# A change to a kernel

A Trainium2 kernel in raw Bass for eight cores. Each change is traced through the code before it is run; then its result is given, and at the end why.

## The inputs

The reference program's inputs, by name, type and shape, before any split over the cores:

~~~text
L0_attn_x: float32 [4, 4096, 2048]
L0_attn_Wq: float32 [2048, 2048]
L0_attn_bq: float32 [2048]
L0_attn_Wk: float32 [2048, 2048]
L0_attn_bk: float32 [2048]
L0_attn_Wv: float32 [2048, 2048]
L0_attn_bv: float32 [2048]
L0_attn_Wo: float32 [2048, 2048]
L0_attn_bo: float32 [2048]
L0_ffn_ln_w: float32 [2048]
L0_ffn_ln_b: float32 [2048]
L0_ffn_W1: float32 [8192, 2048]
L0_ffn_b1: float32 [8192]
L0_ffn_W2: float32 [2048, 8192]
L0_ffn_b2: float32 [2048]
~~~

## The kernel

This version passes the check below. Parts that the changes do not touch are left out, as marked.

~~~python
import math
import numpy as np
import concourse.bass as bass
import concourse.mybir as mybir
F32 = mybir.dt.float32
BF16 = mybir.dt.bfloat16
I32 = mybir.dt.int32
I16 = mybir.dt.int16
I8 = mybir.dt.int8
AF = mybir.ActivationFunctionType
ALU = mybir.AluOpType
AX = mybir.AxisListType
B, S, E, H, D = 4, 4096, 2048, 16, 128
F1 = 8192
T = 2048
KT = E // 128
INVSQ = 1.0 / math.sqrt(D)
EPS = 1e-5
QCLAMP = 2.0 ** -40
EXPMASK = 0x7F800000
INVBASE = 254 << 23
EXPMASK16 = 0x7F80
INVBASE16 = 254 << 7
MAGIC = 12582912.0
RSQ_SEED = 0x5F3759DF
SQ_SEED = 0x1FBD1DF5
GUARD = 1.06
UNITS = ([("V", 0, 0), ("V", 1, 0), ("K", 0, 0), ("Q", 0, 0), ("V", 2, 0), ("K", 1, 0), ("Q", 1, 0),
          ("K", 2, 0), ("Q", 2, 0), ("K", 3, 0), ("Q", 3, 0), ("V", 3, 0)]
         + [("V", 0, 1), ("K", 0, 1), ("K", 1, 1), ("V", 1, 1), ("K", 2, 1), ("K", 3, 1), ("V", 2, 1), ("V", 3, 1)])
PERIODS = [(u, b) for b in range(4) for u in (0, 1)]
for _u in range(2, len(UNITS)):
    PERIODS += [(_u, b) for b in (range(4) if UNITS[_u][2] == 0 else range(4, 8))]
NP_ = len(PERIODS)
NE = 4 * NP_
USLOT = [0, 1, 2] + [k % 2 for k in range(len(UNITS) - 3)]
UUSE = [sum(1 for w in range(u) if USLOT[w] == USLOT[u]) for u in range(len(UNITS))]
ULAST = [max(p for p in range(NP_) if PERIODS[p][0] == u) for u in range(len(UNITS))]
NQ = 128
def period_of(kind, g, b):
    u = UNITS.index((kind, g, 0 if b < 4 else 1))
    return PERIODS.index((u, b))
def pe_order():
    tiles = {}
    for p, (u, b) in enumerate(PERIODS):
        if u == 0:
            tiles[("before", p)] = range(4 * b, 4 * b + 4)
        if u == 4:
            tiles[("after", p)] = [16 + 2 * b, 17 + 2 * b]
        if u == 11:
            tiles[("after", p)] = [24 + 2 * b, 25 + 2 * b]
    due = None
    for p, (u, b) in enumerate(PERIODS):
        for i in tiles.get(("before", p), ()):
            yield ("T", i)
        for s in range(4):
            yield ("E", 4 * p + s)
            if s == 1 and due is not None:
                yield ("N", due)
                due = None
        if UNITS[u][0] != "V":
            due = p
        for i in tiles.get(("after", p), ()):
            yield ("T", i)
ORDER = list(pe_order())
QAFTER = {}
def _spread():
    slack, done = 0.0, 0
    first = 4 * ULAST[2] + 3
    for n, (what, i) in enumerate(ORDER):
        if what == "E":
            slack += 3.5 - (0.0 if UNITS[PERIODS[i // 4][0]][0] == "V" else 2.4)
            if i < first:
                slack = 0.0
        elif what == "T":
            slack -= 5.0
        elif what == "N":
            slack -= 0.7
        if slack >= 9.3:
            QAFTER[n] = 1
            done += 1
            slack -= 9.3
    return done
QA = _spread()
NC_, ND_ = 14, (9, 5, 4)
NB_ = NQ - QA - NC_ - sum(ND_)
QB = QA + NB_
assert QB % 2 == 0 and QB >= 64
VW = 130
XSLOT = [i % 4 if i < 16 else i % 2 for i in range(32)]
XUSE = [sum(1 for w in range(i) if XSLOT[w] == XSLOT[i]) for i in range(32)]
XPREV = [max([w for w in range(i) if XSLOT[w] == XSLOT[i]], default=None) for i in range(32)]
LASTQ = max(u for u in range(12) if UNITS[u][0] != "V")
def b_chunk(gq):
    return (gq + 1) * NB_ // 64 > gq * NB_ // 64
F1_ORDER = [("F1", 0, 0), ("F1", 0, 1), ("F1", 1, 0), ("F2", 0), ("F1", 1, 1), ("F1", 2, 0), ("F2", 1),
            ("F1", 2, 1), ("F1", 3, 0), ("F2", 2), ("F1", 3, 1), ("F2", 3)]
HALVES = [x[1:] for x in F1_ORDER if x[0] == "F1"]
# ... lines 99 to 101 left out
GSLOT = {(0, 0): 0, (0, 1): 1, (1, 0): 2, (1, 1): 0, (2, 0): 1, (2, 1): 2, (3, 0): 0, (3, 1): 1}
def build():
    nc = bass.Bass("TRN2", target_bir_lowering=False)
    sems = {}
    def sem(name):
        if name not in sems:
            sems[name] = nc.alloc_semaphore(name)
        return sems[name]
    def din(name, shape, dtype=F32):
        return nc.dram_tensor(name, shape, dtype, kind="ExternalInput").ap()
# ... lines 112 to 130 left out
    outT = nc.dram_tensor("outT", [KT, 128, T], F32, kind="ExternalOutput").ap()
    def dtmp(name, shape, dtype):
        return nc.dram_tensor(name, shape, dtype, kind="Internal").ap()
    k_t = dtmp("k_t", [H, 128, S], BF16)
    q_t = dtmp("q_t", [H, 128, T], BF16)
    v_h = dtmp("v_h", [H, 128, 32 * VW], BF16)
    xn_h = dtmp("xn_h", [T, E], BF16)
    xnT_h = dtmp("xnT_h", [KT, 128, T], BF16)
    xlq_h = dtmp("xlq_h", [T, E], BF16)
    w1q = dtmp("w1q", [64, 128, KT * 128], BF16)
# ... lines 141 to 145 left out
    def const(name, shape, dtype):
        size = int(np.prod(shape[1:])) * (2 if dtype in (BF16, I16) else 4)
        t = nc.alloc_sbuf_tensor_at(name, shape, dtype, offset=top[0])
        top[0] += (size + 31) // 32 * 32
        return t
    ident = const("ident", [128, 128], BF16)
    ones = const("ones", [128, 128], BF16)
    bq_s = const("bq_s", [128, H], F32)
    bk_s = const("bk_s", [128, H], F32)
# ... lines 155 to 158 left out
    boe = const("boe", [128, KT], F32)
# ... lines 160 to 168 left out
    pam = const("pam", [128, 128], BF16)
# ... lines 170 to 172 left out
    KB = 1024
    def at(name, shape, dtype, kb):
        return nc.alloc_sbuf_tensor_at(name, shape, dtype, offset=R0 + int(kb * KB))
    xnt = at("xnt", [128, 6, KT, 512], BF16, 0)
# ... lines 177 to 182 left out
    xnb = at("xnb", [128, 2, E], BF16, 168)
    stage = at("stage", [128, 2, 4, 4 * VW], BF16, 176)
    sq = at("sq", [128, 4, 512], BF16, 184.125)
# ... lines 186 to 202 left out
    lnb = at("lnb", [128, E], F32, 196)
    qout2 = at("qout2", [128, 32, 128], BF16, 152)
    xtt = at("xtt", [128, 4, 512], F32, 168)
    acs = at("acs", [128, 2, 512], F32, 176)
    gsl = [at(f"g_{i}", [128, 32, 512], BF16, 32 * i) for i in range(3)]
    xlt = [at("xlt_a", [128, KT, 512], BF16, 96), at("xlt_b", [128, KT, 512], BF16, 168)]
    w1t = at("w1t", [128, 6, KT, 128], BF16, 112)
    w2t = at("w2t", [128, 4, 32, 128], BF16, 136)
    g1 = at("g1", [128, 2, 2, 512], BF16, 184)
    xft = at("xft", [128, 2, 512], BF16, 188)
# ... lines 213 to 216 left out
    psum = nc.alloc_psum_tensor("psum", [128, 8, 512], F32)
    def bk(i):
        return psum[:, i, :]
    def av_part(s):
        return psum[:, 4 + 2 * s:6 + 2 * s, 0:2 * VW].rearrange("p b (j c) -> p b j c", c=VW)
    def at_part(s):
        return psum[:, 4 + 2 * s:6 + 2 * s, 384:512].bitcast(BF16)
    def tp_half(n):
        return psum[:, 5 + n % 2, :].bitcast(BF16)
    def v_evict_count(e):
        a = sum(1 for x in range(e + 1) if UNITS[PERIODS[x // 4][0]][0] == "V")
        return a, e + 1 - a
    EV = [v_evict_count(e) for e in range(NE)]
    def is_v(e):
        return UNITS[PERIODS[e // 4][0]][0] == "V"
    def wait_evicted(eng, e):
        if is_v(e):
            eng.wait_ge(sem("s_vev"), EV[e][0])
        else:
            eng.wait_ge(sem("v_rope"), EV[e][1])
    def wait_stored(eng, p):
        eng.wait_ge(sem(f"st_done{p % 2}"), 16 * (p // 2 + 1))
    NORMS = [i for what, i in ORDER if what == "N"]
    NCOL = {}
    for p in range(NP_):
        kind, g, _ = UNITS[PERIODS[p][0]]
# ... lines 243 to 246 left out
    def bcast_mid(a2d, n, m):
        return bass.AP(a2d.tensor, a2d.offset, [a2d.ap[0], [0, n], [1, m]])
    def bcast_in(a2d, n, m):
        return bass.AP(a2d.tensor, a2d.offset, [a2d.ap[0], [1, n], [0, m]])
    def chunk_src(c):
        src = w1h if c < 64 else w2h
        c = c % 64
        return src[c // 2, :, (c % 2) * 2048:(c % 2 + 1) * 2048]
    NQK = sum(1 for e in range(NE) if not is_v(e))
    with nc.Block() as blk:
        @blk.gpsimd
        def _(g):
            g.memset(ones[:], 1.0).then_inc(sem("g_ones"), 1)
            g.dma_start(ident[:], eye).then_inc(sem("c_id"), 16)
            def load_unit(u):
                kind, grp, _ = UNITS[u]
                src = {"V": wv_u, "K": wk_u, "Q": wq_u}[kind]
                s = USLOT[u]
                for k4 in range(4):
                    g.dma_start(wsl[s][:, 4 * k4:4 * k4 + 4, :],
                                src[grp, :, k4 * 2048:(k4 + 1) * 2048]).then_inc(sem(f"w_ld{s}"), 16)
            load_unit(0)
            for dst, src, name in ((bq_s, bqT, "c_bq"), (bk_s, bkT, "c_bk"), (bv_s, bvT, "c_bv"),
                                   (bo_s, boT, "c_bo"), (b1_s, b1T, "c_b1"), (b2_s, b2T, "c_b2")):
                g.dma_start(dst[:], src).then_inc(sem(name), 16)
            g.wait_ge(sem("s_xn"), 2)
            load_unit(1)
            g.wait_ge(sem("s_xn"), 6)
            load_unit(2)
            g.dma_start(cosb[:], cosT[:, 0:T]).then_inc(sem("c_cos"), 16)
            g.dma_start(ssb[:], ssT[:, 0:T]).then_inc(sem("c_ss"), 16)
            def rope_sum(e, nr):
                p = e // 4
                g.wait_ge(sem("v_rope"), nr + 1)
                if e % 4 == 0 and p >= 2:
                    wait_stored(g, p - 2)
                g.tensor_tensor(stage[:, p % 2, e % 4, 0:512], t1[:, nr % 2, :], t2[:, nr % 2, :],
                                ALU.add).then_inc(sem("v_st"), 1)
            after = {}
            for u in range(3, len(UNITS)):
# ... lines 287 to 294 left out
                    g.wait_ge(sem("t_e"), e + 1)
# ... lines 296 to 305 left out
                    g.wait_ge(sem("s_sq"), NQK)
                    g.dma_start(nall[:].rearrange("p a b -> p (a b)"), nsrc).then_inc(sem("nm_ld"), 16)
            def load_wo(wu):
                for k4 in range(4):
                    g.dma_start(wos[wu % 2][:, 4 * k4:4 * k4 + 4, :],
                                wo_u[wu, :, k4 * 2048:(k4 + 1) * 2048]).then_inc(sem(f"wo_ld{wu % 2}"), 16)
            g.wait_ge(sem("t_e"), NE)
# ... lines 313 to 315 left out
            def load_q(c):
                if c >= NQ:
                    return
                g.dma_start(qin[:, c % 2, :], chunk_src(c)).then_inc(sem(f"q_ldp{c % 2}"), 16)
            def after_q(c):
                g.wait_ge(sem("v_q"), c + 1)
                if c % 2 == 1:
                    et, gg = divmod(c // 2 - 32, 2)
                    g.dma_start(w2q[et, :, gg * 4096:(gg + 1) * 4096],
                                qout2[:].rearrange("p a b -> p (a b)")).then_inc(sem("q_st2"), 16)
                load_q(c + 2)
# ... lines 327 to 335 left out
            for r in range(64 + 1):
                if r < 64:
                    tb, et = r // 16, r % 16
                    tok = slice(tb * 512, (tb + 1) * 512)
                    if r == 0:
                        for p in range(2):
                            g.wait_ge(sem(f"ac_st{p}"), 16 * 32)
                        g.wait_ge(sem("xnt_st"), 16 * 4)
                    if r >= 2:
                        g.wait_ge(sem("v_out"), r - 1)
                    g.dma_start(xft[:, r % 2, :], xnT_h[et, :, tok]).then_inc(sem(f"xf_ld{r % 2}"), 16)
                    g.dma_start(acl[:, r % 2, :], acc_h[et, :, tok]).then_inc(sem(f"ac_ld{r % 2}"), 16)
                if r >= 1:
                    q = r - 1
# ... lines 350 to 355 left out
        def _(sy):
            def load_x(i):
                if XPREV[i] is not None:
                    sy.wait_ge(sem("s_xn"), XPREV[i] + 1)
                sy.dma_start(xb[XSLOT[i]][:], xs[i * 128:(i + 1) * 128, :]).then_inc(sem(f"x_ld{XSLOT[i]}"), 16)
            def load_q(c):
                if c >= QB + 2:
                    return
                if c < 2:
                    sy.wait_ge(sem("t_e"), 4 * ULAST[2] + 4)
                sy.dma_start(qin[:, c % 2, :], chunk_src(c)).then_inc(sem(f"q_ld{c % 2}"), 16)
            def after_q(c):
                sy.wait_ge(sem("v_q"), c + 1)
                if c % 2 == 1:
                    if c < 64:
                        pair = c // 2
                        for s in range(2):
                            dst = w1q[2 * pair + s].rearrange("(a b) x -> b a x", a=2)
                            src = qout[64 * s:64 * s + 64].rearrange("b (a x) o -> b a (x o)", a=2)
                            sy.dma_start(dst, src).then_inc(sem("q_st"), 16)
                    else:
                        et, gg = divmod(c // 2 - 32, 2)
                        sy.dma_start(w2q[et, :, gg * 4096:(gg + 1) * 4096],
                                     qout[:].rearrange("p a b -> p (a b)")).then_inc(sem("q_st"), 32)
                load_q(c + 2)
# ... lines 381 to 394 left out
            def load_head0():
                sy.wait_ge(sem("s_tp"), 64)
                sy.wait_ge(sem("xn_st0"), 16 * 8)
                sy.wait_ge(sem("xn_st1"), 16 * 8)
                load_head(0)
            for i in range(4):
                load_x(i)
            c = 0
            for n, (what, i) in enumerate(ORDER):
                if what == "T" and i + 4 < 16:
                    load_x(i + 4)
                elif what == "T" and 14 <= i and i + 2 < 32:
                    load_x(i + 2)
# ... lines 408 to 410 left out
                for _ in range(QAFTER.get(n, 0)):
                    after_q(c)
                    c += 1
                if what == "E" and i == 4 * ULAST[17] + 3:
                    load_head0()
            sy.wait_ge(sem("t_e"), NE)
            load_head(1)
            for par in range(2):
                sy.wait_ge(sem(f"st_done{par}"), 16 * (NP_ // 2))
            sy.wait_ge(sem("v_st"), NQK)
            sy.wait_ge(sem("s_sq"), NQK)
            sy.wait_ge(sem("v_cn"), 1)
            def load_p(m):
                if m >= 2:
                    sy.wait_ge(sem("v_prep"), m - 1)
                sy.dma_start(xp[:, m % 2, :], xn_h[m * 128:(m + 1) * 128, :]).then_inc(sem(f"p_ld{m % 2}"), 16)
            load_p(0)
            load_p(1)
            sy.dma_start(lnw[:], lnw_t).then_inc(sem("c_lnw"), 16)
            sy.dma_start(lnb[:], lnb_t).then_inc(sem("c_lnb"), 16)
            for gq in range(64):
# ... lines 432 to 436 left out
                if gq % 4 == 3:
                    m = gq // 4
                    sy.wait_ge(sem("v_prep"), m + 1)
                    sy.dma_start(xlq_h[m * 128:(m + 1) * 128, :], xq[:]).then_inc(sem("xlq_st"), 16)
                    if m + 2 < 16:
                        load_p(m + 2)
            assert c == QB
            def load_xlt(tb):
                if tb == 1:
                    sy.wait_ge(sem("v_c"), 64)
                    sy.wait_ge(sem("ac_st0"), 16 * 32)
                    sy.wait_ge(sem("ac_st1"), 16 * 32)
                if tb >= 2:
                    sy.wait_ge(sem("t_f"), 64 * (tb - 1))
                for kt in range(KT):
                    sy.dma_start(xlt[tb % 2][:, kt, :],
                                 xlq_h[tb * 512:(tb + 1) * 512, kt * 128:(kt + 1) * 128],
                                 transpose=True).then_inc(sem(f"xl_ld{tb % 2}"), 16)
            def load_w1(f):
                t_, a = HALVES[f // 32]
                ot = a * 32 + f % 32
                if f >= 6:
                    sy.wait_ge(sem("t_f"), f - 5)
                sy.dma_start(w1t[:, f % 6].rearrange("p a b -> p (a b)"),
                             w1q[ot]).then_inc(sem(f"w1_ld{f % 6}"), 16)
            def load_w2(m):
                r, a = F2_SEQ[m]
                et = r % 16
                if m >= 4:
                    sy.wait_ge(sem("t_w2"), m - 3)
                sy.dma_start(w2t[:, m % 4].rearrange("p a b -> p (a b)"),
                             w2q[et, :, a * 4096:(a + 1) * 4096]).then_inc(sem(f"w2_ld{m % 4}"), 16)
            def load_xt(n):
                wu, tb, e4 = n // 16, (n // 4) % 4, n % 4
                if n >= 4:
                    sy.wait_ge(sem("v_c"), n - 3)
                sy.dma_start(xtt[:, n % 4, :],
                             xT[wu * 4 + e4, :, tb * 512:(tb + 1) * 512]).then_inc(sem(f"xt_ld{n % 4}"), 16)
            sy.wait_ge(sem("t_p"), 1024)
            sy.wait_ge(sem("v_av"), 64)
            for n in range(4):
                load_xt(n)
            sy.wait_ge(sem("xlq_st"), 16 * 16)
            load_xlt(0)
            sy.wait_ge(sem("q_st"), 32 * (QB // 2))
            for f in range(6):
                load_w1(f)
            for n in range(4, 64):
                load_xt(n)
            load_xlt(1)
            f = m = 0
            for step in F1_ORDER:
                if step[0] == "F1":
                    for _ in range(32):
                        if f >= 6:
                            load_w1(f)
                        f += 1
                else:
                    if step[1] == 0:
                        sy.wait_ge(sem("q_st2"), 16 * ((NQ - QB) // 2))
                    if step[1] + 2 < 4:
                        load_xlt(step[1] + 2)
                    for _ in range(32):
                        load_w2(m)
                        m += 1
        @blk.tensor
        def _(t):
            t.wait_ge(sem("c_id"), 16)
            t.wait_ge(sem("g_ones"), 1)
            ntp = 0
            for what, i in ORDER:
                if what == "T":
                    t.wait_ge(sem("s_xn"), i + 1)
                    for hf in range(2):
                        if ntp >= 2:
                            t.wait_ge(sem("s_tp"), ntp - 1)
                        dst = tp_half(ntp)
                        for k in range(8):
# ... lines 515 to 520 left out
                    t.wait_ge(sem("s_sq"), 4 * (k + 1))
# ... lines 522 to 532 left out
                    t.wait_ge(sem("s_tp"), 2 * (4 * b + 4))
# ... lines 534 to 543 left out
                    mm.then_inc(sem("t_e"), 1)
            for e in range(NE - 5, NE):
                wait_evicted(t, e)
            def back(gq):
                t.wait_ge(sem("v_an"), gq + 1)
                for j in range(4):
                    mm = t.transpose(at_part(gq % 2)[:, j // 2, (j % 2) * 128:(j % 2 + 1) * 128],
                                     an[:, gq % 2, j, :], ident[:])
                mm.then_inc(sem("t_at"), 1)
# ... lines 553 to 584 left out
            def bias_part(wu):
                if wu == 0:
                    t.wait_ge(sem("c_bv"), 16)
                if wu < 2:
                    t.wait_ge(sem("v_av"), 64)
                else:
                    t.wait_ge(sem("v_boe"), wu - 1)
                for e4 in range(4):
                    for kt in range(KT):
                        mm = t.matmul(psum[:, 6 + wu % 2, e4:e4 + 1], wos[wu % 2][:, kt, e4 * 128:(e4 + 1) * 128],
                                      bv_s[:, kt:kt + 1], start=(kt == 0), stop=(kt == KT - 1))
                mm.then_inc(sem("t_bv"), 1)
# ... lines 597 to 621 left out
            RING = [6, 7, 4, 5, 0, 1, 2, 3]
            ev = []
            f = m = 0
            def wait_bank(n):
                if n < 2:
                    t.wait_ge(sem("v_boe"), 3 + n)
                elif n < 8:
                    t.wait_ge(sem("v_c"), 59 + n - 2)
                else:
                    kind, k = ev[n - 8]
                    t.wait_ge(sem("s_e1" if kind == "F1" else "s_e2"), k + 1)
            for step in F1_ORDER:
                if step[0] == "F1":
                    tb = step[1]
                    t.wait_ge(sem(f"xl_ld{tb % 2}"), 256 * (tb // 2 + 1))
                    for _ in range(32):
                        n = len(ev)
                        wait_bank(n)
                        t.wait_ge(sem(f"w1_ld{f % 6}"), 16 * (f // 6 + 1))
                        for kt in range(KT):
                            mm = t.matmul(bk(RING[n % 8]), w1t[:, f % 6, kt, :], xlt[tb % 2][:, kt, :],
                                          start=(kt == 0), stop=(kt == KT - 1))
                        mm.then_inc(sem("t_f"), 1)
                        ev.append(("F1", f))
                        f += 1
                else:
                    tb = step[1]
                    first = len(ev)
                    for r, a in F2_PARTS[tb]:
# ... lines 651 to 656 left out
                        for k in range(32):
                            mm = t.matmul(bk(RING[n % 8]), w2t[:, m % 4, k, :], gsl[GSLOT[(tb, a)]][:, k, :],
                                          start=(a == 0 and k == 0), stop=(a == 1 and k == 31))
                        mm.then_inc(sem("t_w2"), 1)
                        m += 1
        @blk.scalar
        def _(sc):
            def normalize(i):
                sc.wait_ge(sem("v_ln"), i + 1)
                if i >= 2:
                    sc.wait_ge(sem("t_tp"), 2 * (i - 1))
                    if i - 2 < 16:
                        sc.wait_ge(sem(f"xn_st{i % 2}"), 16 * ((i - 2) // 2 + 1))
                sc.activation(xnb[:, i % 2, :], xb[XSLOT[i]][:], AF.Identity,
                              bias=stt[:, i % 2, 7:8], scale=stt[:, i % 2, 4:5]).then_inc(sem("s_xn"), 1)
                if i < 16:
                    sc.wait_ge(sem("s_xn"), i + 1)
                    sc.dma_start(xn_h[i * 128:(i + 1) * 128, :], xnb[:, i % 2, :]).then_inc(sem(f"xn_st{i % 2}"), 16)
            def square(e, k):
                sc.wait_ge(sem("v_st"), k + 1)
                if k % 4 == 0 and k >= 4:
                    sc.wait_ge(sem("t_n"), k // 4)
                p = e // 4
                sc.activation(sq[:, k % 4, :], stage[:, p % 2, e % 4, 0:512], AF.Square).then_inc(sem("s_sq"), 1)
                if e % 4 == 3:
                    kind, grp, _ = UNITS[PERIODS[p][0]]
                    b = PERIODS[p][1]
                    dst = (k_t if kind == "K" else q_t)[4 * grp:4 * grp + 4, :, b * 512:(b + 1) * 512]
                    sc.dma_start(dst.rearrange("h d t -> d h t"),
                                 stage[:, p % 2, :, 0:512]).then_inc(sem(f"st_done{p % 2}"), 16)
            normalize(0)
            normalize(1)
            ntp = nv = nk = non = 0
            late = []
            for what, i in ORDER:
                if what == "T":
                    b = i // 4
                    for hf in range(2):
                        sc.wait_ge(sem("t_tp"), ntp + 1)
                        if b >= 6 and i % 4 == 0 and hf == 0:
                            last = max(p for p in range(NP_) if PERIODS[p][1] == b - 6)
                            sc.wait_ge(sem("t_e"), 4 * last + 4)
                            if b - 6 < 4:
                                sc.wait_ge(sem("xnt_st"), 16 * (b - 5))
                        sc.activation(xnt[:, b % 6, 8 * hf:8 * hf + 8, (i % 4) * 128:(i % 4 + 1) * 128],
                                      tp_half(ntp).rearrange("p (a c) -> p a c", c=128),
                                      AF.Copy).then_inc(sem("s_tp"), 1)
                        ntp += 1
                    if i % 4 == 3 and b < 4:
                        sc.wait_ge(sem("s_tp"), ntp)
                        if b >= 1:
                            sc.wait_ge(sem("xnt_st"), 16 * b)
                        sc.dma_start(xnT_h[:, :, b * 512:(b + 1) * 512].rearrange("a p t -> p a t"),
                                     xnt[:, b, :, :]).then_inc(sem("xnt_st"), 16)
                    if i + 2 < 32:
                        normalize(i + 2)
                elif what == "E":
                    e = i
                    if late:
                        square(late.pop(), nk)
                        nk += 1
                    if is_v(e):
                        p = e // 4
                        sc.wait_ge(sem("t_e"), e + 1)
                        if e % 4 == 0 and p >= 2:
                            wait_stored(sc, p - 2)
# ... lines 723 to 734 left out
                        if e % 4 == 3:
# ... lines 736 to 738 left out
                            sc.dma_start(v_h[4 * grp:4 * grp + 4, :, b * 4 * VW:(b + 1) * 4 * VW].rearrange("h p x -> p h x"),
                                         stage[:, p % 2]).then_inc(sem(f"st_done{p % 2}"), 16)
                    else:
                        late.append(e)
            assert not late
            sc.wait_ge(sem("v_cn"), 1)
            for gp in range(1024):
                h = gp // 64
# ... lines 747 to 749 left out
                sc.activation(pt[:, gp % 6, :], psum[:, 2 * (gp % 2):2 * (gp % 2) + 2, :].rearrange("p a b -> p (a b)"),
                              AF.Exp, bias=cneg[:, h:h + 1], scale=INVSQ).then_inc(sem("s_p"), 1)
            for n in range(64):
                wu, tb, e4 = n // 16, (n // 4) % 4, n % 4
                sc.wait_ge(sem("v_c"), n + 1)
                sc.dma_start(acc_h[wu * 4 + e4, :, tb * 512:(tb + 1) * 512],
                             acs[:, n % 2, :]).then_inc(sem(f"ac_st{n % 2}"), 16)
            RING = [6, 7, 4, 5, 0, 1, 2, 3]
            sc.wait_ge(sem("c_b1"), 16)
            sc.wait_ge(sem("c_b2"), 16)
            n = f = r = 0
            for step in F1_ORDER:
                if step[0] == "F1":
# ... lines 763 to 766 left out
                    for j in range(32):
                        pr = (f // 2) % 2
                        sc.wait_ge(sem("t_f"), f + 1)
                        ot = half[1] * 32 + j
                        sc.activation(g1[:, pr, f % 2, :], bk(RING[n % 8]), AF.Identity,
                                      bias=b1_s[:, ot:ot + 1]).then_inc(sem("s_e1"), 1)
                        f += 1
                        n += 1
                        if j % 2 == 1:
                            if j == 1 and before:
                                sc.wait_ge(sem("t_w2"), 32 * (before[-1][0] + 1))
                            sc.wait_ge(sem("s_e1"), f)
                            sc.activation(gs[:, j - 1:j + 1, :].rearrange("p a t -> p (a t)"),
                                          g1[:, pr].rearrange("p a t -> p (a t)"),
                                          AF.Gelu_apprx_tanh).then_inc(sem("s_g"), 1)
                else:
                    for et in range(16):
# ... lines 784 to 786 left out
                        sc.activation(h2[:, r % 2, :], bk(RING[n % 8]), AF.Identity,
                                      bias=b2_s[:, et:et + 1]).then_inc(sem("s_e2"), 1)
                        r += 1
                        n += 1
        @blk.vector
        def _(v):
            own = [0]
            def mark(ins):
                ins.then_inc(sem("v_own"), 1)
                own[0] += 1
            def mine():
                v.wait_ge(sem("v_own"), own[0])
# ... lines 799 to 814 left out
            def stats(x, k):
                for j in range(4):
                    ins = v.bn_stats(bst[:, k, j, :], x[:, j * 512:(j + 1) * 512])
                mark(ins)
                mine()
                mark(v.bn_aggr(stt[:, k, 0:2], bst[:, k].rearrange("p a b -> p (a b)")))
                mine()
                rstd(stt[:, k], stt[:, k, 1:2])
            def layernorm(i):
                k = i % 2
                v.wait_ge(sem(f"x_ld{XSLOT[i]}"), 16 * (XUSE[i] + 1))
                if i >= 2:
                    v.wait_ge(sem("s_xn"), i - 1)
                stats(xb[XSLOT[i]], k)
                v.scalar_tensor_tensor(stt[:, k, 7:8], stt[:, k, 0:1], -1.0, stt[:, k, 4:5],
                                       ALU.mult, ALU.mult).then_inc(sem("v_ln"), 1)
            def quant(c):
                k = c % 2
                x = qin[:, k, :]
                x3 = x.rearrange("p (j o) -> p j o", o=64)
                if c < QB + 2:
                    v.wait_ge(sem(f"q_ld{k}"), 16 * (c // 2 + 1))
                else:
                    v.wait_ge(sem(f"q_ldp{k}"), 16 * ((c - QB - 2) // 2 + 1))
                mark(v.tensor_reduce(qam[:], x.rearrange("p (j o) -> p o j", o=64), AX.X, ALU.max,
                                     apply_absolute_value=True))
                mine()
                mark(v.tensor_single_scalar(qsc[:].bitcast(I32), qam[:].bitcast(I32), EXPMASK, ALU.bitwise_and))
                mine()
                mark(v.tensor_scalar(qsc[:], qsc[:], QCLAMP, 2.0 ** -6, ALU.max, ALU.mult))
                mine()
                mark(v.tensor_scalar(qiv[:].bitcast(I32), qsc[:].bitcast(I32), -1, INVBASE, ALU.mult, ALU.add))
                mine()
                x8 = qin[:, k, 0:512].bitcast(I8).rearrange("p (j o) -> p j o", o=64)
                mark(v.tensor_tensor(x8, x3, bcast_mid(qiv[:], 32, 64), ALU.mult))
                mine()
                if c < QB:
                    dst = qout
                    if k == 0 and c >= 2:
                        v.wait_ge(sem("q_st"), 32 * (c // 2))
                else:
                    dst = qout2
                    if k == 0 and c >= QB + 2:
                        v.wait_ge(sem("q_st2"), 16 * ((c - QB) // 2))
                v.tensor_tensor(dst[:, :, k * 64:(k + 1) * 64], x8, bcast_mid(qsc[:], 32, 64),
                                ALU.mult).then_inc(sem("v_q"), 1)
            def rope_products(e, nr):
# ... lines 862 to 865 left out
                cols = slice(b * 512, (b + 1) * 512)
                bias = bk_s if kind == "K" else bq_s
                ps = bk(e % 5)
                v.wait_ge(sem("t_e"), e + 1)
                if nr % 2 == 0 and nr == 0:
                    for name in ("c_bq", "c_bk"):
                        v.wait_ge(sem(name), 16)
                half = 1 if PERIODS[p][1] >= 4 else 0
                v.wait_ge(sem("c_cos"), 16 * (half + 1))
                v.wait_ge(sem("c_ss"), 16 * (half + 1))
                k = nr % 2
                if nr >= 2:
                    v.wait_ge(sem("v_st"), nr - 1)
                v.scalar_tensor_tensor(t1[:, k, :], ps, bias[:, h:h + 1], cosb[:, cols], ALU.add, ALU.mult)
                v.scalar_tensor_tensor(t2[0:64, k, :], psum[64:128, e % 5, :], bias[64:128, h:h + 1],
# ... lines 881 to 958 left out
                        v.wait_ge(sem("xlq_st"), 16 * m)
                    v.tensor_tensor(xq[:].rearrange("p (j b) -> p j b", b=64), hb3,
                                    bcast_mid(psc[:, 0:64], 32, 64), ALU.mult).then_inc(sem("v_prep"), 1)
            def normalize(gq):
                s = gq % 2
                v.wait_ge(sem("t_p"), 16 * (gq + 1))
                got = av_part(s)
                r4 = rec[:, s, :].rearrange("p (b j) -> p b j", b=2)
                mark(v.reciprocal(r4, got[:, :, :, D]))
                mine()
                if gq >= 2:
                    v.wait_ge(sem("t_at"), gq - 1)
                rb = bass.AP(r4.tensor, r4.offset, [r4.ap[0], [2, 2], [1, 2], [0, D]])
                v.tensor_tensor(an[:, s].rearrange("p (b j) d -> p b j d", b=2), got[:, :, :, 0:D], rb,
                                ALU.mult).then_inc(sem("v_an"), 1)
            def keep(gq):
                h, qb = gq // 4, gq % 4
                v.wait_ge(sem("t_at"), gq + 1)
                v.tensor_copy(av[:, h, qb * 512:(qb + 1) * 512].rearrange("p (b q) -> p b q", b=2),
                              at_part(gq % 2)).then_inc(sem("v_av"), 1)
# ... lines 979 to 989 left out
            for n in range(64):
# ... lines 991 to 996 left out
                    v.wait_ge(sem("v_boe"), wu + 1)
                v.wait_ge(sem("t_c"), n + 1)
                v.wait_ge(sem(f"xt_ld{n % 4}"), 16 * (n // 4 + 1))
                if n >= 2:
                    v.wait_ge(sem(f"ac_st{n % 2}"), 16 * (n // 2))
                v.scalar_tensor_tensor(acs[:, n % 2, :], bk(n % 6), boe[:, et:et + 1], xtt[:, n % 4, :],
                                       ALU.add, ALU.add).then_inc(sem("v_c"), 1)
                if n % 4 == 3 and n // 4 < NC_:
                    quant(c)
                    c += 1
            def gquant(hidx, quarter):
                x = gsl[GSLOT[HALVES[hidx]]][:, :, quarter * 128:(quarter + 1) * 128]
                if quarter == 0:
                    v.wait_ge(sem("s_g"), 16 * (hidx + 1))
                mark(v.tensor_reduce(pam[:], x.rearrange("p j t -> p t j"), AX.X, ALU.max,
                                     apply_absolute_value=True))
                mine()
                mark(v.tensor_single_scalar(psc[:].bitcast(I16), pam[:].bitcast(I16), EXPMASK16, ALU.bitwise_and))
                mine()
# ... lines 1016 to 1026 left out
            def epilogue(r):
                v.wait_ge(sem("s_e2"), r + 1)
                v.wait_ge(sem(f"xf_ld{r % 2}"), 16 * (r // 2 + 1))
                if r >= 1:
                    v.wait_ge(sem("v_out"), r)
                mark(v.tensor_tensor(fo[:], xft[:, r % 2, :], h2[:, r % 2, :], ALU.add))
                mine()
                v.wait_ge(sem(f"ac_ld{r % 2}"), 16 * (r // 2 + 1))
                if r >= 2:
                    v.wait_ge(sem(f"o_st{r % 2}"), 16 * (r // 2))
                v.tensor_tensor(ob[:, r % 2, :], fo[:], acl[:, r % 2, :], ALU.add).then_inc(sem("v_out"), 1)
# ... lines 1038 to 1059 left out
PERM = np.arange(E).reshape(64, 2, 16).transpose(2, 1, 0).reshape(-1)
_ROPE_BASE = 10000.0
def _rope_tables():
    inv_freq = 1.0 / _ROPE_BASE ** (np.arange(0, D, 2, dtype=np.float32) / D)
    pos = np.arange(S, dtype=np.float32)
    freqs = np.outer(pos, inv_freq)
    emb = np.concatenate([freqs, freqs], axis=-1)
    cos = np.cos(emb).astype(np.float32)
    sin = np.sin(emb).astype(np.float32)
    ss = np.concatenate([sin[:, :64], -sin[:, 64:]], axis=1)
    return cos, ss
def _units(w):
    return np.ascontiguousarray(w.T.reshape(KT, 128, 4, 512).transpose(2, 1, 0, 3).reshape(4, 128, KT * 512))
def _cols(b):
    return np.ascontiguousarray(b.reshape(-1, 128).T)
def _stage(inputs, core, shared, cos, ss):
    b, h = core // 2, core % 2
    x = inputs["L0_attn_x"]
    perm = np.concatenate([np.arange(h * T, (h + 1) * T), np.arange((1 - h) * T, (2 - h) * T)])
    d = dict(shared)
    d["xs"] = np.ascontiguousarray(x[b][perm][:, PERM])
    d["xT"] = np.ascontiguousarray(x[b, h * T:(h + 1) * T][:, PERM].T.reshape(KT, 128, T))
    d["cosT"] = np.ascontiguousarray(cos[perm].T)
    d["ssT"] = np.ascontiguousarray(ss[perm].T)
    return d
# ... lines 1085 to 1118 left out
~~~

## The check

Each version is built for the chip and then run in the instruction-level simulator with its race detector on. The run must end, and the outputs must be finite and agree with the reference within bounds. A version can fail by a data race, a semaphore race, a deadlock, NaN or inf, wrong values, a read of memory that it has not written, or a refusal by the build. The simulator fills memory that was never written with NaN and refuses most reads of bytes that still belong to an earlier tile.

## Change 1, to the kernel above

~~~diff
--- before.py
+++ after.py
@@ -41,27 +41,26 @@
     u = UNITS.index((kind, g, 0 if b < 4 else 1))
     return PERIODS.index((u, b))
 def pe_order():
-    tiles = {}
+    first = [[p for p, (u, b) in enumerate(PERIODS) if u == w] for w in range(len(UNITS))]
+    slots = []
+    for b in range(3):
+        slots += [(first[u][b], s) for u in (0, 1) for s in (1, 3)]
+    slots += [(p, s) for p in first[4] for s in (1, 3)]
+    slots += [(first[11][0], 3)] + [(p, s) for p in first[11][1:] + first[12][:1] for s in (1, 3)][:7]
+    tiles = {x: 4 + k for k, x in enumerate(slots)}
+    due = None
+    for i in range(4):
+        yield ("T", i)
     for p, (u, b) in enumerate(PERIODS):
-        if u == 0:
-            tiles[("before", p)] = range(4 * b, 4 * b + 4)
-        if u == 4:
-            tiles[("after", p)] = [16 + 2 * b, 17 + 2 * b]
-        if u == 11:
-            tiles[("after", p)] = [24 + 2 * b, 25 + 2 * b]
-    due = None
-    for p, (u, b) in enumerate(PERIODS):
-        for i in tiles.get(("before", p), ()):
-            yield ("T", i)
         for s in range(4):
             yield ("E", 4 * p + s)
             if s == 1 and due is not None:
                 yield ("N", due)
                 due = None
+            if (p, s) in tiles:
+                yield ("T", tiles[p, s])
         if UNITS[u][0] != "V":
             due = p
-        for i in tiles.get(("after", p), ()):
-            yield ("T", i)
 ORDER = list(pe_order())
 QAFTER = {}
 def _spread():
@@ -82,7 +81,7 @@
             slack -= 9.3
     return done
 QA = _spread()
-NC_, ND_ = 14, (9, 5, 4)
+NC_, ND_ = 16, (8, 5, 3)
 NB_ = NQ - QA - NC_ - sum(ND_)
 QB = QA + NB_
 assert QB % 2 == 0 and QB >= 64
@@ -203,10 +202,11 @@
     lnb = at("lnb", [128, E], F32, 196)
     qout2 = at("qout2", [128, 32, 128], BF16, 152)
     xtt = at("xtt", [128, 4, 512], F32, 168)
-    acs = at("acs", [128, 2, 512], F32, 176)
+    acs = at("acs", [128, 8, 512], F32, 80)
     gsl = [at(f"g_{i}", [128, 32, 512], BF16, 32 * i) for i in range(3)]
     xlt = [at("xlt_a", [128, KT, 512], BF16, 96), at("xlt_b", [128, KT, 512], BF16, 168)]
-    w1t = at("w1t", [128, 6, KT, 128], BF16, 112)
+    gtmp = at("gtmp", [128, 32, 128], BF16, 112)
+    w1t = at("w1t", [128, 4, KT, 128], BF16, 120)
     w2t = at("w2t", [128, 4, 32, 128], BF16, 136)
     g1 = at("g1", [128, 2, 2, 512], BF16, 184)
     xft = at("xft", [128, 2, 512], BF16, 188)
@@ -234,6 +234,7 @@
             eng.wait_ge(sem("s_vev"), EV[e][0])
         else:
             eng.wait_ge(sem("v_rope"), EV[e][1])
+            eng.wait_ge(sem("s_sq"), EV[e][1])
     def wait_stored(eng, p):
         eng.wait_ge(sem(f"st_done{p % 2}"), 16 * (p // 2 + 1))
     NORMS = [i for what, i in ORDER if what == "N"]
@@ -269,9 +270,9 @@
             for dst, src, name in ((bq_s, bqT, "c_bq"), (bk_s, bkT, "c_bk"), (bv_s, bvT, "c_bv"),
                                    (bo_s, boT, "c_bo"), (b1_s, b1T, "c_b1"), (b2_s, b2T, "c_b2")):
                 g.dma_start(dst[:], src).then_inc(sem(name), 16)
-            g.wait_ge(sem("s_xn"), 2)
+            g.wait_ge(sem("s_xn"), 1)
             load_unit(1)
-            g.wait_ge(sem("s_xn"), 6)
+            g.wait_ge(sem("s_xn"), 8)
             load_unit(2)
             g.dma_start(cosb[:], cosT[:, 0:T]).then_inc(sem("c_cos"), 16)
             g.dma_start(ssb[:], ssT[:, 0:T]).then_inc(sem("c_ss"), 16)
@@ -338,8 +339,8 @@
                     tb, et = r // 16, r % 16
                     tok = slice(tb * 512, (tb + 1) * 512)
                     if r == 0:
-                        for p in range(2):
-                            g.wait_ge(sem(f"ac_st{p}"), 16 * 32)
+                        for p in range(8):
+                            g.wait_ge(sem(f"ac_st{p}"), 16 * 8)
                         g.wait_ge(sem("xnt_st"), 16 * 4)
                     if r >= 2:
                         g.wait_ge(sem("v_out"), r - 1)
@@ -401,6 +402,9 @@
                 load_x(i)
             c = 0
             for n, (what, i) in enumerate(ORDER):
+                if what == "T" and i < 16:
+                    sy.wait_ge(sem("s_xn"), i + 1)
+                    sy.dma_start(xn_h[i * 128:(i + 1) * 128, :], xnb[:, i % 2, :]).then_inc(sem(f"xn_st{i % 2}"), 16)
                 if what == "T" and i + 4 < 16:
                     load_x(i + 4)
                 elif what == "T" and 14 <= i and i + 2 < 32:
@@ -411,6 +415,11 @@
                 for _ in range(QAFTER.get(n, 0)):
                     after_q(c)
                     c += 1
+                for b in range(4):
+                    if what == "E" and i == 4 * ULAST[5 + b] + 3:
+                        sy.wait_ge(sem("s_tp"), 8 * (b + 1))
+                        sy.dma_start(xnT_h[:, :, b * 512:(b + 1) * 512].rearrange("a p t -> p a t"),
+                                     xnt[:, b, :, :]).then_inc(sem("xnt_st"), 16)
                 if what == "E" and i == 4 * ULAST[17] + 3:
                     load_head0()
             sy.wait_ge(sem("t_e"), NE)
@@ -441,24 +450,21 @@
                     if m + 2 < 16:
                         load_p(m + 2)
             assert c == QB
-            def load_xlt(tb):
-                if tb == 1:
+            def load_xlt(tb, kt):
+                if kt == 0 and tb == 1:
                     sy.wait_ge(sem("v_c"), 64)
-                    sy.wait_ge(sem("ac_st0"), 16 * 32)
-                    sy.wait_ge(sem("ac_st1"), 16 * 32)
-                if tb >= 2:
+                elif kt == 0 and tb >= 2:
                     sy.wait_ge(sem("t_f"), 64 * (tb - 1))
-                for kt in range(KT):
-                    sy.dma_start(xlt[tb % 2][:, kt, :],
-                                 xlq_h[tb * 512:(tb + 1) * 512, kt * 128:(kt + 1) * 128],
-                                 transpose=True).then_inc(sem(f"xl_ld{tb % 2}"), 16)
+                sy.dma_start(xlt[tb % 2][:, kt, :],
+                             xlq_h[tb * 512:(tb + 1) * 512, kt * 128:(kt + 1) * 128],
+                             transpose=True).then_inc(sem(f"xl_ld{tb % 2}"), 16)
             def load_w1(f):
                 t_, a = HALVES[f // 32]
                 ot = a * 32 + f % 32
-                if f >= 6:
-                    sy.wait_ge(sem("t_f"), f - 5)
-                sy.dma_start(w1t[:, f % 6].rearrange("p a b -> p (a b)"),
-                             w1q[ot]).then_inc(sem(f"w1_ld{f % 6}"), 16)
+                if f >= 4:
+                    sy.wait_ge(sem("t_f"), f - 3)
+                sy.dma_start(w1t[:, f % 4].rearrange("p a b -> p (a b)"),
+                             w1q[ot]).then_inc(sem(f"w1_ld{f % 4}"), 16)
             def load_w2(m):
                 r, a = F2_SEQ[m]
                 et = r % 16
@@ -474,31 +480,33 @@
                              xT[wu * 4 + e4, :, tb * 512:(tb + 1) * 512]).then_inc(sem(f"xt_ld{n % 4}"), 16)
             sy.wait_ge(sem("t_p"), 1024)
             sy.wait_ge(sem("v_av"), 64)
-            for n in range(4):
+            for n in range(64):
                 load_xt(n)
-            sy.wait_ge(sem("xlq_st"), 16 * 16)
-            load_xlt(0)
-            sy.wait_ge(sem("q_st"), 32 * (QB // 2))
-            for f in range(6):
-                load_w1(f)
-            for n in range(4, 64):
-                load_xt(n)
-            load_xlt(1)
+                if n == 8:
+                    sy.wait_ge(sem("xlq_st"), 16 * 16)
+                if 8 <= n < 40 and n % 2 == 0:
+                    load_xlt(0, (n - 8) // 2)
+                if n == 40:
+                    sy.wait_ge(sem("q_st"), 32 * (QB // 2))
+                if 40 <= n < 44:
+                    load_w1(n - 40)
             f = m = 0
             for step in F1_ORDER:
                 if step[0] == "F1":
-                    for _ in range(32):
-                        if f >= 6:
+                    for k in range(32):
+                        if f >= 4:
                             load_w1(f)
                         f += 1
+                        if step == ("F1", 0, 1) and k % 2 == 1:
+                            load_xlt(1, k // 2)
                 else:
                     if step[1] == 0:
                         sy.wait_ge(sem("q_st2"), 16 * ((NQ - QB) // 2))
-                    if step[1] + 2 < 4:
-                        load_xlt(step[1] + 2)
-                    for _ in range(32):
+                    for k in range(32):
                         load_w2(m)
                         m += 1
+                        if k % 2 == 1 and step[1] + 2 < 4:
+                            load_xlt(step[1] + 2, k // 2)
         @blk.tensor
         def _(t):
             t.wait_ge(sem("c_id"), 16)
@@ -637,9 +645,9 @@
                     for _ in range(32):
                         n = len(ev)
                         wait_bank(n)
-                        t.wait_ge(sem(f"w1_ld{f % 6}"), 16 * (f // 6 + 1))
+                        t.wait_ge(sem(f"w1_ld{f % 4}"), 16 * (f // 4 + 1))
                         for kt in range(KT):
-                            mm = t.matmul(bk(RING[n % 8]), w1t[:, f % 6, kt, :], xlt[tb % 2][:, kt, :],
+                            mm = t.matmul(bk(RING[n % 8]), w1t[:, f % 4, kt, :], xlt[tb % 2][:, kt, :],
                                           start=(kt == 0), stop=(kt == KT - 1))
                         mm.then_inc(sem("t_f"), 1)
                         ev.append(("F1", f))
@@ -669,25 +677,27 @@
                         sc.wait_ge(sem(f"xn_st{i % 2}"), 16 * ((i - 2) // 2 + 1))
                 sc.activation(xnb[:, i % 2, :], xb[XSLOT[i]][:], AF.Identity,
                               bias=stt[:, i % 2, 7:8], scale=stt[:, i % 2, 4:5]).then_inc(sem("s_xn"), 1)
-                if i < 16:
-                    sc.wait_ge(sem("s_xn"), i + 1)
-                    sc.dma_start(xn_h[i * 128:(i + 1) * 128, :], xnb[:, i % 2, :]).then_inc(sem(f"xn_st{i % 2}"), 16)
             def square(e, k):
-                sc.wait_ge(sem("v_st"), k + 1)
+                if k == 0:
+                    sc.wait_ge(sem("c_bq"), 16)
+                    sc.wait_ge(sem("c_bk"), 16)
+                sc.wait_ge(sem("t_e"), e + 1)
                 if k % 4 == 0 and k >= 4:
                     sc.wait_ge(sem("t_n"), k // 4)
-                p = e // 4
-                sc.activation(sq[:, k % 4, :], stage[:, p % 2, e % 4, 0:512], AF.Square).then_inc(sem("s_sq"), 1)
-                if e % 4 == 3:
-                    kind, grp, _ = UNITS[PERIODS[p][0]]
-                    b = PERIODS[p][1]
-                    dst = (k_t if kind == "K" else q_t)[4 * grp:4 * grp + 4, :, b * 512:(b + 1) * 512]
-                    sc.dma_start(dst.rearrange("h d t -> d h t"),
-                                 stage[:, p % 2, :, 0:512]).then_inc(sem(f"st_done{p % 2}"), 16)
+                kind, grp, _ = UNITS[PERIODS[e // 4][0]]
+                h = 4 * grp + e % 4
+                sc.activation(sq[:, k % 4, :], bk(e % 5), AF.Square,
+                              bias=(bk_s if kind == "K" else bq_s)[:, h:h + 1]).then_inc(sem("s_sq"), 1)
+            def store_kq(p):
+                kind, grp, _ = UNITS[PERIODS[p][0]]
+                b = PERIODS[p][1]
+                sc.wait_ge(sem("v_st"), EV[4 * p + 3][1])
+                dst = (k_t if kind == "K" else q_t)[4 * grp:4 * grp + 4, :, b * 512:(b + 1) * 512]
+                sc.dma_start(dst.rearrange("h d t -> d h t"),
+                             stage[:, p % 2, :, 0:512]).then_inc(sem(f"st_done{p % 2}"), 16)
             normalize(0)
-            normalize(1)
             ntp = nv = nk = non = 0
-            late = []
+            held = None
             for what, i in ORDER:
                 if what == "T":
                     b = i // 4
@@ -696,25 +706,15 @@
                         if b >= 6 and i % 4 == 0 and hf == 0:
                             last = max(p for p in range(NP_) if PERIODS[p][1] == b - 6)
                             sc.wait_ge(sem("t_e"), 4 * last + 4)
-                            if b - 6 < 4:
-                                sc.wait_ge(sem("xnt_st"), 16 * (b - 5))
+                            sc.wait_ge(sem("xnt_st"), 16 * (b - 5))
                         sc.activation(xnt[:, b % 6, 8 * hf:8 * hf + 8, (i % 4) * 128:(i % 4 + 1) * 128],
                                       tp_half(ntp).rearrange("p (a c) -> p a c", c=128),
                                       AF.Copy).then_inc(sem("s_tp"), 1)
                         ntp += 1
-                    if i % 4 == 3 and b < 4:
-                        sc.wait_ge(sem("s_tp"), ntp)
-                        if b >= 1:
-                            sc.wait_ge(sem("xnt_st"), 16 * b)
-                        sc.dma_start(xnT_h[:, :, b * 512:(b + 1) * 512].rearrange("a p t -> p a t"),
-                                     xnt[:, b, :, :]).then_inc(sem("xnt_st"), 16)
-                    if i + 2 < 32:
-                        normalize(i + 2)
+                    if i + 1 < 32:
+                        normalize(i + 1)
                 elif what == "E":
                     e = i
-                    if late:
-                        square(late.pop(), nk)
-                        nk += 1
                     if is_v(e):
                         p = e // 4
                         sc.wait_ge(sem("t_e"), e + 1)
@@ -739,8 +739,14 @@
                             sc.dma_start(v_h[4 * grp:4 * grp + 4, :, b * 4 * VW:(b + 1) * 4 * VW].rearrange("h p x -> p h x"),
                                          stage[:, p % 2]).then_inc(sem(f"st_done{p % 2}"), 16)
                     else:
-                        late.append(e)
-            assert not late
+                        square(e, nk)
+                        nk += 1
+                    if e % 4 == 1 and held is not None:
+                        store_kq(held)
+                        held = None
+                    if e % 4 == 3 and not is_v(e):
+                        held = e // 4
+            assert held is None
             sc.wait_ge(sem("v_cn"), 1)
             for gp in range(1024):
                 h = gp // 64
@@ -753,7 +759,7 @@
                 wu, tb, e4 = n // 16, (n // 4) % 4, n % 4
                 sc.wait_ge(sem("v_c"), n + 1)
                 sc.dma_start(acc_h[wu * 4 + e4, :, tb * 512:(tb + 1) * 512],
-                             acs[:, n % 2, :]).then_inc(sem(f"ac_st{n % 2}"), 16)
+                             acs[:, n % 8, :]).then_inc(sem(f"ac_st{n % 8}"), 16)
             RING = [6, 7, 4, 5, 0, 1, 2, 3]
             sc.wait_ge(sem("c_b1"), 16)
             sc.wait_ge(sem("c_b2"), 16)
@@ -773,6 +779,9 @@
                         f += 1
                         n += 1
                         if j % 2 == 1:
+                            if j == 1 and hidx == 2:
+                                for par in range(8):
+                                    sc.wait_ge(sem(f"ac_st{par}"), 16 * 8)
                             if j == 1 and before:
                                 sc.wait_ge(sem("t_w2"), 32 * (before[-1][0] + 1))
                             sc.wait_ge(sem("s_e1"), f)
@@ -997,9 +1006,9 @@
                     v.wait_ge(sem("v_boe"), wu + 1)
                 v.wait_ge(sem("t_c"), n + 1)
                 v.wait_ge(sem(f"xt_ld{n % 4}"), 16 * (n // 4 + 1))
-                if n >= 2:
-                    v.wait_ge(sem(f"ac_st{n % 2}"), 16 * (n // 2))
-                v.scalar_tensor_tensor(acs[:, n % 2, :], bk(n % 6), boe[:, et:et + 1], xtt[:, n % 4, :],
+                if n >= 8:
+                    v.wait_ge(sem(f"ac_st{n % 8}"), 16 * (n // 8))
+                v.scalar_tensor_tensor(acs[:, n % 8, :], bk(n % 6), boe[:, et:et + 1], xtt[:, n % 4, :],
                                        ALU.add, ALU.add).then_inc(sem("v_c"), 1)
                 if n % 4 == 3 and n // 4 < NC_:
                     quant(c)
@@ -1008,8 +1017,12 @@
                 x = gsl[GSLOT[HALVES[hidx]]][:, :, quarter * 128:(quarter + 1) * 128]
                 if quarter == 0:
                     v.wait_ge(sem("s_g"), 16 * (hidx + 1))
-                mark(v.tensor_reduce(pam[:], x.rearrange("p j t -> p t j"), AX.X, ALU.max,
-                                     apply_absolute_value=True))
+                mark(v.tensor_single_scalar(gtmp[:].bitcast(I16), x.bitcast(I16), 0x7FFF, ALU.bitwise_and))
+                for half in (16, 8, 4, 2):
+                    mine()
+                    mark(v.tensor_tensor(gtmp[:, 0:half, :], gtmp[:, 0:half, :], gtmp[:, half:2 * half, :], ALU.max))
+                mine()
+                mark(v.tensor_tensor(pam[:], gtmp[:, 0, :], gtmp[:, 1, :], ALU.max))
                 mine()
                 mark(v.tensor_single_scalar(psc[:].bitcast(I16), pam[:].bitcast(I16), EXPMASK16, ALU.bitwise_and))
                 mine()
~~~

### Trace

1. Hunks, in order.
- `pe_order`: tiles 4..31 move to positions after single `E` entries.
- `NC_, ND_`: quantisation counts.
- `acs` goes from 2 slots at 176 KB to 8 at 80 KB; `gtmp` is new at 112 KB; `w1t` drops to 4 slots at 120 KB.
- `wait_evicted` also waits `s_sq`.
- gpsimd: `s_xn` thresholds 1 and 8; eight `ac_st` semaphores.
- sync: issues the `xn_h` and `xnT_h` stores; `load_xlt` works per `kt`; `w1_ld` modulo 4; loads interleaved.
- tensor: `w1t` modulo 4.
- scalar: `square` reads PSUM `bk(e % 5)`; `store_kq` is delayed; `normalize` is one ahead; `ac_st` modulo 8, with a wait at `hidx == 2`.
- vector: `acs` modulo 8; `gquant` reduces by a max tree in `gtmp`.

2. Slots in `pe_order`. Units 0 and 1, b = 0..2, give 12 positions (tiles 4..15). Unit 4 gives 8 (16..23). Unit 11's first period at s = 3 takes tile 24, and the next seven take 25..31, the last at unit 12's first period. Block 1 needs tiles 4..7; they follow E 1, 3, 5, 7 and E 8 is the first to use block 1. Tile 24 writes xnt slot 0. Its scalar wait is `t_e >= 4 * last + 4`, with `last` being unit 11, b = 0, and tile 24 comes right after that period's s = 3. Tile 28 (slot 1) follows unit 11's period b = 2, after b = 1 ended. No cycle on the PE.

3. `_spread` counts. NP_ = 80 and NE = 320; accumulation starts at E 47. From there 96 V entries give 336 and 177 others give 194.7; 16 tiles take 80 and 45 norms take 31.5. The net 419.2 / 9.3 gives QA = 45. The tail NC_ + sum(ND_) is 16 + 16 = 32, as 14 + 18 was. NB_ = 51 and QB = 96, even and at least 64. The assertion holds.

4. Could the start deadlock? Sync at T 0 waits `s_xn >= 1`, from `normalize(0)`. Scalar runs `normalize(i + 1)` after evicting T i, and PE T i+1 waits for it. Besides its own `x_ld` load, layernorm(i) needs only `s_xn >= i - 1`. `load_unit(2)` waits `s_xn >= 8`; tile 7's normalise follows T 6, inside period 1, before unit 2. No cycle appears in the printed lines.

5. xnb stores on sync. The store of i waits `s_xn >= i + 1`. `normalize(i + 2)` waits `xn_st{i % 2}` at 16 * (i // 2 + 1) before overwriting. The next store of that parity waits `s_xn >= i + 3`, so at most one DMA is in flight per semaphore. This closes on those two waits.

6. `square` from PSUM. The bias makes the input k + bias before rotation; rotation keeps the norm of each pair. `s_sq` counts one per non-V entry, and `wait_evicted` requires `s_sq >= EV[e][1]`, so the PE does not overwrite the bank early. For k = 4 scalar waits `t_n >= 1`; the PE reaches that N after s = 1 of the next period, which needs only entries five back evicted. No deadlock. `store_kq` waits `v_st` at EV[4p+3][1], after all four sums; unit 18 is V, so `held` ends as None.

7. Are the two PSUM readers ordered? Scalar waits `t_e >= e + 1` and reads `bk(e % 5)`; vector waits the same value and reads the same bank. Neither waits for the other. The Trainium skill's PSUM page says ScalarE-read with VectorE-read on one bank and quadrant raises a collision on hardware. So the pair is a hazard on the chip. Both are reads with no conflicting bytes, so whether the simulator's detector counts it is not settled by the code. It stays open as a possible bank conflict.

8. `xnT_h` stores, before and after. Four DMAs, b = 0..3, all add 16 to `xnt_st`. The old scalar code put `sc.wait_ge(sem("xnt_st"), 16 * b)` before each issue with b >= 1, so store b started only after store b-1 landed. That wait is deleted. The new sync block waits only `s_tp >= 8 * (b + 1)` and issues at the ORDER ends of units 5, 6, 7 and 8.
Does another sync wait stand in for it? The printed ones in the interval are `after_q`'s `v_q` and the loads; none depends on `xnt_st`. Lines 408 to 410 are left out but unchanged by the diff. The quantiser's chain uses `q_ld` and `q_st`, not `xnt_st`.

9. Who waits on partial counts? Scalar: `sc.wait_ge(sem("xnt_st"), 16 * (b - 5))`, so 16 at tile 24 and 32 at tile 28. All four stores are issued in program order before the `E` entries of unit 11, and sync has no wait on `xnt_st` between them. So, by `xnt_st` alone, 16 could be made of store 1's increments, or a mixture, and would not show that store 0 has left xnt slot 0, which tile 24 overwrites. The Trainium skill's DMA page says completion is not FIFO per issuing engine, and that two DMAs in flight sharing one semaphore let a wait pass early. By `xnt_st` alone, the wait is therefore one that different increments could meet. The gpsimd wait of 64 is a total and is sound. In time the stores lie four periods apart, so data would usually be right; the order is not established by `xnt_st` alone.

10. `acs` and `ac_st`. 8 * 2 KiB = 16 KiB, at 80..96, inside `gsl[2]`. HALVES index 2 is (1, 0), slot 2, and scalar waits all eight `ac_st` at 128 before its first Gelu there. Each slot's vector write waits `ac_st{n % 8}` at 16 * (n // 8), so each semaphore has one DMA outstanding. Other tensors at 80..96 during this phase are in left-out lines; no claim is made.

11. `gtmp` and `w1t`. `gtmp` is 8 KiB, 112..120; `w1t` is 16 KiB, 120..136; `w2t` starts at 136. `load_w1` waits `t_f >= f - 3`, matching modulo 4. The max tree marks and waits between levels, halves 16, 8, 4, 2 then 1, and all but the last, which writes `pam`, write in0's own elements in place. It closes.

12. `load_xlt`. Slot 1 waits `v_c >= 64` before overwriting `xtt`; tb = 2 waits `t_f >= 64`, tb = 3 waits 128, reached because F1 through (2, 0) precedes F2 1. All transposes stay on sync. `load_xt(8)` precedes the `xlq_st` wait, whose stores were issued earlier. No cycle.

13. Weighing. Space, counts and deadlock close. Two possible hazards remain: the unordered PSUM reads of step 7, which are reads only, and the deleted `xnt_st` ordering of step 9, whose partial waits are ambiguous by `xnt_st` alone. The second is the firmer finding; a semaphore race on `xnt_st` is the forecast, with the bank conflict as the alternative.

Verdict before the run: it fails with a semaphore race (chance of passing: 27 in 100).

### Result

The version failed with a data race.

~~~text
PsumBankConflict: PSUM bank conflict (core 0): DVE READ(psum) and the earlier Activation READ(psum) both use PSUM bank 2, partitions 0-31, and nothing orders them: the earlier instruction is Activation instruction #92 and engine DVE is only synchronized with Activation instructions through #85.
Prior Instruction I-33123 : ACT Activation out=[dt.bfloat16@sq_76_set:[[2048, 128], [1, 512]]] in=[dt.float32@psum_set+1024:[[4096, 128], [1, 512]], dt.float32@bk_s_46_set:[[16, 128], [1, 1]], 1, 0] func=ActivationFunctionType.Square  update:S[s_sq]++1
Current Instruction I-38738 : DVE TensorScalarPtr out=[dt.float32@t1_77_set:[[1024, 128], [1, 512]]] in=[dt.float32@psum_set+1024:[[4096, 128], [1, 512]], dt.float32@bk_s_46_set:[[16, 128], [1, 1]], dt.bfloat16@cosb_80_set:[[2048, 128], [1, 512]]] op0=AluOpType.add reverse0=False op1=AluOpType.mult reverse1=False apply_transpose=False is_tensor_scalar_addr=False is_scalar_tensor_tensor=True is_tensor_tensor_scan=False negate_second_output=False 
~~~

## Trying a fix

Step 7 found this: Activation instruction #92 is the Square in `square`, and the DVE read is the `t1` product in `rope_products`, both on PSUM bank 2; `t_e` orders neither. One must wait for the other. Step 9's unordered `xnt_st` stores are mended too.

~~~diff
--- before.py
+++ after.py
@@ -419,4 +419,6 @@
                     if what == "E" and i == 4 * ULAST[5 + b] + 3:
                         sy.wait_ge(sem("s_tp"), 8 * (b + 1))
+                        if b >= 1:
+                            sy.wait_ge(sem("xnt_st"), 16 * b)
                         sy.dma_start(xnT_h[:, :, b * 512:(b + 1) * 512].rearrange("a p t -> p a t"),
                                      xnt[:, b, :, :]).then_inc(sem("xnt_st"), 16)
@@ -683,4 +685,5 @@
                     sc.wait_ge(sem("c_bk"), 16)
                 sc.wait_ge(sem("t_e"), e + 1)
+                sc.wait_ge(sem("v_rope"), k + 1)
                 if k % 4 == 0 and k >= 4:
                     sc.wait_ge(sem("t_n"), k // 4)
~~~

`v_rope` rises once per non-V entry, so `k + 1` puts each square after the products of its own entry; the PE's two eviction waits order the bank's next use. The old square already depended on `v_rope` through `v_st`, so a deadlock is unlikely. The `xnt_st` wait makes each partial count name its stores. No space changes. What remains is a hidden overlap of `acs`, `gtmp` or `w1t` with a tensor in left-out lines. Chance of passing: 77 in 100.

The patched version passed the check.

The run confirms that ordering the two readers clears the reported conflict. The patch cures it at the cost of the overlap: `square` starts after the rope products, though it still reads PSUM and need not wait for `v_st`. A wait on `s_sq` in `rope_products` might have ordered the pair too. The increment of `v_rope` stands in left-out lines; that it comes once per non-V entry, after the products, is read from `wait_evicted` and `rope_sum`. The `xnt_st` hunk was not tested alone, so the run does not show that it was needed; the patched version was not run on a chip.

## Why change 1 failed

The deciding rule is in the message and on the Trainium skill's PSUM page: two engines may not access one bank and quadrant at once, reads against reads included. Before the change, `square` read the SBUF tile `stage` after `v_st`, so for a K or Q entry vector was the only one of the two engines that read the bank. On a chip, overlapping reads raise `PSUM_COLLISION` with status 1004, and colliding reads mostly return wrong data.

The trace in hindsight. Step 7 quoted the page's rule and then left the pair open: "Both are reads with no conflicting bytes, so whether the simulator's detector counts it is not settled by the code." The page judges by bank and quadrant, and so does the message. Two identical `t_e` waits settled it, and the first K unit meets the conflict long before the `xnt_st` wait at tile 24.

Step 13 then ranked that certain conflict below step 9. The rule behind step 9 is sound, but no run reported `xnt_st`: the first run stopped earlier, and the patched version carries an added wait there. In the printed lines of change 1, no wait on `xnt_st` orders a later store's increments after the scalar's wait or after the increments that the wait counts. That alone does not show the fault of step 9: the quantiser's loads go out behind the stores on sync's queue, vector waits for them through `q_ld` before tile 24, and step 9 did not follow that chain.

Step 3's counts hold: from E 47 there are 96 V entries and 177 others, net 419.2, so QA = 45.

To carry over. When an operand moves from SBUF to PSUM, list every other engine that reads or writes that bank and quadrant and find the wait between them; on trn2 two reads conflict as well, and a shared wait on the producer orders neither reader.
